# Moving the degree normalisation and the chunk-key preparation from the start of a pass to its last groups, and reordering the start of each pass

A Trainium2 kernel in raw Bass, reviewed for correctness before it was run.

## The reference

~~~python
import numpy as np
import jax
import jax.numpy as jnp
def _softmax(x, axis=-1):
    return jax.nn.softmax(x, axis=axis)
def _gelu(x):
    return jax.nn.gelu(x, approximate=True)
def _silu(x):
    return jax.nn.silu(x)
def _sigmoid(x):
    return jax.nn.sigmoid(x)
def _layernorm(x, axis=-1, eps=1e-05):
    m = jnp.mean(x, axis=axis, keepdims=True)
    v = jnp.var(x, axis=axis, keepdims=True)
    return (x - m) / jnp.sqrt(v + eps)
def _scatter_add(tgt, idx, src, axis=0):
    return tgt.at[idx].add(src)
def _segment_sum(src, seg, n):
    return jax.ops.segment_sum(src, seg, n)
kernel_name = 'mk_gnn_resnorm_d2_gnn_r32_5f3256'
def setup_inputs(seed: int=0):
    np.random.seed(seed)
    _w = jnp.asarray
    def _rec_inputs():
        import jax
        import jax.numpy as jnp
        _gk = jax.random.key(seed)
        x = -0.0003713 + 1 * jax.random.normal(jax.random.fold_in(_gk, 1), (3125, 128), jnp.float32)
        _s = jax.random.randint(jax.random.fold_in(_gk, 2), (50000,), 0, 3125, jnp.int32)
        _d = jax.random.randint(jax.random.fold_in(_gk, 3), (50000,), 0, 3125, jnp.int32)
        _loop = jnp.arange(3125, dtype=jnp.int32)
        src = jnp.concatenate([_s, _d, _loop])
        dst = jnp.concatenate([_d, _s, _loop])
        _o = jnp.argsort(dst, stable=True)
        src = src[_o]
        dst = dst[_o]
        edge_attr_32 = 0.000312547 + 1.00004 * jax.random.normal(jax.random.fold_in(_gk, 11), (103125, 32), jnp.float32)
        edge_weight = jax.random.uniform(jax.random.fold_in(_gk, 13), (103125,), jnp.float32, 0.0, 1)
        return (x, src, dst, edge_attr_32, edge_weight)
    x, src, dst, edge_attr_32, edge_weight = _rec_inputs()
    def _L0_gnn_setup():
        import jax, jax.numpy as jnp
        import numpy as np
        N = 3125
        E = 15625
        C_IN = 128
        C_OUT = 128
        C_EDGE = 32
        MESSAGE_STEPS = 2
        def _xavier(key, fan_in, fan_out):
            limit = float(np.sqrt(6.0 / (fan_in + fan_out)))
            return jax.random.uniform(key, (fan_in, fan_out), jnp.float32, -limit, limit)
        key = jax.random.key(seed)
        k = jax.random.split(key, 6)
        x = jax.random.normal(k[0], (N, C_IN), jnp.float32)
        edge_index = jax.random.randint(k[1], (2, E), 0, N, jnp.int64)
        edge_attr = jax.random.normal(k[2], (E, C_EDGE), jnp.float32)
        We1 = _xavier(k[3], 2 * C_IN + C_EDGE, C_OUT)
        be1 = jnp.zeros((C_OUT,), jnp.float32)
        We2 = _xavier(k[4], C_OUT, C_OUT)
        be2 = jnp.zeros((C_OUT,), jnp.float32)
        bias = jnp.zeros((C_OUT,), jnp.float32)
        return {'x': x, 'edge_index': edge_index, 'edge_attr': edge_attr, 'We1': We1, 'be1': be1, 'We2': We2, 'be2': be2, 'bias': bias}
    _L0_gnn_all = _L0_gnn_setup()
    _L0_gnn_in = {k: v for k, v in _L0_gnn_all.items() if k in ('We1', 'be1', 'We2', 'be2', 'bias')}
    del _L0_gnn_all
    def _L1_gnn_setup():
        import jax, jax.numpy as jnp
        import numpy as np
        N_NODES = 3125
        N_EDGES = 100000
        D = 128
        def gcn_conv(x, weight, bias, edge_index, edge_weight):
            n = x.shape[0]
            src, dst = (edge_index[0], edge_index[1])
            loop = jnp.arange(n, dtype=src.dtype)
            src = jnp.concatenate([src, loop])
            dst = jnp.concatenate([dst, loop])
            ew = jnp.concatenate([edge_weight, jnp.ones((n,), dtype=edge_weight.dtype)])
            deg = jax.ops.segment_sum(ew, dst, num_segments=n)
            dinv = jnp.where(deg > 0, jax.lax.rsqrt(jnp.where(deg > 0, deg, 1.0)), 0.0)
            norm = dinv[src] * ew * dinv[dst]
            h = x @ weight.T
            msg = h[src] * norm[:, None]
            out = jax.ops.segment_sum(msg, dst, num_segments=n)
            return out + bias
        key = jax.random.key(seed)
        k1, k2, k3, k4, k5 = jax.random.split(key, 5)
        x = jax.random.normal(k1, (N_NODES, D), dtype=jnp.float32)
        weight = jax.random.normal(k2, (D, D), dtype=jnp.float32) * (1.0 / np.sqrt(D))
        bias = jax.random.normal(k3, (D,), dtype=jnp.float32) * 0.01
        edge_weight = jax.random.uniform(k4, (N_EDGES,), dtype=jnp.float32)
        edge_index = jax.random.randint(k5, (2, N_EDGES), 0, N_NODES, dtype=jnp.int64 if jax.config.jax_enable_x64 else jnp.int32)
        return {'x': x, 'weight': weight, 'bias': bias, 'edge_weight': edge_weight, 'edge_index': edge_index}
    _L1_gnn_all = _L1_gnn_setup()
    _L1_gnn_in = {k: v for k, v in _L1_gnn_all.items() if k in ('weight', 'bias')}
    del _L1_gnn_all
    return {'x': x, 'src': src, 'dst': dst, 'edge_attr_32': edge_attr_32, 'edge_weight': edge_weight, 'L0_gnn_We1': _L0_gnn_in['We1'], 'L0_gnn_be1': _L0_gnn_in['be1'], 'L0_gnn_We2': _L0_gnn_in['We2'], 'L0_gnn_be2': _L0_gnn_in['be2'], 'L0_gnn_bias': _L0_gnn_in['bias'], 'L1_gnn_weight': _L1_gnn_in['weight'], 'L1_gnn_bias': _L1_gnn_in['bias']}
def reference(x, src, dst, edge_attr_32, edge_weight, L0_gnn_We1, L0_gnn_be1, L0_gnn_We2, L0_gnn_be2, L0_gnn_bias, L1_gnn_weight, L1_gnn_bias):
    import jax
    import jax.numpy as jnp
    def _L0_gnn_ref(x, edge_index, edge_attr, We1, be1, We2, be2, bias):
        import jax, jax.numpy as jnp
        import numpy as np
        N = 3125
        E = 15625
        C_IN = 128
        C_OUT = 128
        C_EDGE = 32
        MESSAGE_STEPS = 2
        def _xavier(key, fan_in, fan_out):
            limit = float(np.sqrt(6.0 / (fan_in + fan_out)))
            return jax.random.uniform(key, (fan_in, fan_out), jnp.float32, -limit, limit)
        ei = edge_index[0]
        ej = edge_index[1]
        h = x
        for _ in range(MESSAGE_STEPS):
            h_i = h[ei]
            h_j = h[ej]
            edge_input = jnp.concatenate([h_i, h_j, edge_attr], axis=-1)
            m_ij = jax.nn.relu(edge_input @ We1 + be1) @ We2 + be2
            m = jax.ops.segment_sum(m_ij, ej, num_segments=N)
            h = h + m
        return h + bias
    def _L1_gnn_ref(x, weight, bias, edge_weight, edge_index):
        import jax, jax.numpy as jnp
        import numpy as np
        N_NODES = 3125
        N_EDGES = 100000
        D = 128
        def gcn_conv(x, weight, bias, edge_index, edge_weight):
            n = x.shape[0]
            src, dst = (edge_index[0], edge_index[1])
            loop = jnp.arange(n, dtype=src.dtype)
            src = jnp.concatenate([src, loop])
            dst = jnp.concatenate([dst, loop])
            ew = jnp.concatenate([edge_weight, jnp.ones((n,), dtype=edge_weight.dtype)])
            deg = jax.ops.segment_sum(ew, dst, num_segments=n)
            dinv = jnp.where(deg > 0, jax.lax.rsqrt(jnp.where(deg > 0, deg, 1.0)), 0.0)
            norm = dinv[src] * ew * dinv[dst]
            h = x @ weight.T
            msg = h[src] * norm[:, None]
            out = jax.ops.segment_sum(msg, dst, num_segments=n)
            return out + bias
        h = gcn_conv(x, weight, bias, edge_index, edge_weight)
        h = jax.nn.relu(h)
        h = h + x
        return h
    edge_index = jnp.stack([src, dst])
    x = _layernorm(x + _L0_gnn_ref(x, edge_index, edge_attr_32, L0_gnn_We1, L0_gnn_be1, L0_gnn_We2, L0_gnn_be2, L0_gnn_bias), axis=-1)
    x = _layernorm(x + _L1_gnn_ref(x, L1_gnn_weight, L1_gnn_bias, edge_weight, edge_index), axis=-1)
    return x
_drawn_inputs = setup_inputs
def setup_inputs(seed=0):
    import zlib
    import numpy as np
    out = dict(_drawn_inputs(seed))
    spreads = {'L0_gnn_be1': (0.0, 0.1), 'L0_gnn_be2': (0.0, 0.1), 'L0_gnn_bias': (0.0, 2.0)}
    factors = {'edge_weight': 21.334, 'L1_gnn_bias': 8.0}
    for name, (base, spread) in spreads.items():
        noise = np.random.default_rng([zlib.crc32(name.encode()), seed]).standard_normal(out[name].shape)
        drawn = base * np.exp(spread * noise) if base else spread * noise
        out[name] = jnp.asarray(drawn.astype(out[name].dtype))
    for name, factor in factors.items():
        out[name] = (out[name] * factor).astype(out[name].dtype)
    return out
~~~

## The kernel before

This version passed the check below.

Parts that the change does not touch are left out, as marked.

~~~python
import concourse.bass as bass
from concourse import mybir
from contextlib import ExitStack
P = 128
NODES = 3125
EDGES = 103125
CE = 32
TILES = 26
NPAD = TILES * P
CH = 8
HALF = CH // 2
GE = CH * P
NG = -(-EDGES // GE)
PAIRS = (NG - 1) // 2
W = 64
CW = 8
HI = -(-NODES // P)
MID = HI * P // 2
BATCHES = (NG - 5) // 4
OWN_AT = CH - 1
PARTS4 = [(0, 6), (6, 6), (12, 6), (18, 7)]
KEYS = HI * CW
NWIN = -(-NODES // W)
OFF = 8191
BLK = 2 * P
NBLK = NPAD // BLK
EPS = 1e-5
TURN = "EPPEPEP" * 2
SIZE = {"E": 2, "P": 1}
def groups_in(items):
    return sum(SIZE[kind] for kind in items)
TG = groups_in(TURN)
TURNS = NG // TG
E_TURN, P_TURN = TURN.count("E"), TURN.count("P")
E_LAST = E_TURN * TURNS
P_LAST = P_TURN * TURNS
E_LAG, P_LAG = 3, 2
QUADS = [(q, min(4, TILES - q)) for q in range(0, TILES, 4)]
PIECES = [(t, min(7, TILES - t)) for t in range(0, TILES, 7)]
OUT_ACT = [t for t in range(1, 20, 2)]
OUT_DVE = [t for t in range(TILES) if t not in OUT_ACT]
OUTS = [(0, 1), (1, 1), (2, 2)] + QUADS[1:]
FULL = NODES // P
REST = NODES - FULL * P
def build(nc, xT, src_g, src_em, src_row, dst_row, dst_em, w_em, eaT, We1, be1, We2, be2, bias0, W1T, bias1,
          out, p_dram, q_dram, z_dram, base_dram, span_dram, cbase_dram):
    f32, bf16, f16, i32 = mybir.dt.float32, mybir.dt.bfloat16, mybir.dt.float16, mybir.dt.int32
    ALU, ACT, AX = mybir.AluOpType, mybir.ActivationFunctionType, mybir.AxisListType
    ctx = ExitStack()
    with ctx:
        def sb(name, shape, dt=f32):
            return ctx.enter_context(nc.sbuf_tensor(name, shape, dt))
        def sem(name):
            return ctx.enter_context(nc.semaphore(name))
# ... lines 55 to 157 left out
        ps = ctx.enter_context(nc.psum_tensor("ps", [P, 8, 512], f32))
        def hot_bf(s):
            return hot[s][:, :, 1, :].bitcast(bf16)[:, :, 0:W]
        def ps_pre(s, h):
            return ps[:, 2 * s + h, :]
        def ps_agg(s):
            return ps[:, 4 + s, 0:W]
        def ps_cw(s):
            return ps[0:4, 4 + s, W:2 * W]
        ps_own = ps[:, 6, :]
        ps_ids = ps[:, 7, :].bitcast(f16)[:, 0:4 * P]
        const_in = sem("const_in")
        meta_in = sem("meta_in")
        grp_in = sem("grp_in")
        x_in = [sem(f"x_in{i}") for i in range(len(PIECES))]
        xs_in = sem("xs_in")
        wpq_in = sem("wpq_in")
        be1_in = sem("be1_in")
        base_out = sem("base_out")
        base_in = sem("base_in")
        pool_const = sem("pool_const")
        dve_const = sem("dve_const")
        bounds = sem("bounds")
        flag_ready = sem("flag_ready")
        rel_ready = sem("rel_ready")
# ... lines 183 to 278 left out
        USES = [PAIRS + 1, PAIRS]
        TAILS = [3 * USES[0] + 2, 3 * USES[1] + 2]
# ... lines 281 to 328 left out
        LAST_USE = 2 * (PAIRS + 1) + P_LAST // 2 + 1
        @block.sync
        def _(sp):
            sp.dma_start(dgrp, dst_row.rearrange("(g c p) -> g c p", c=CH, p=P)).then_inc(grp_in, 16)
            sp.dma_start(wpq[:, :, :], We1[0:2 * P, :].rearrange("(a f) n -> f a n", a=2)).then_inc(wpq_in, 16)
            for i in range(0, len(PIECES), 2):
                cols = slice(PIECES[i][0] * P, min(sum(PIECES[i]) * P, NODES))
                sp.dma_start(hT[:, cols], xT[:, cols]).then_inc(x_in[i], 16)
            sp.dma_start(be1_bc[:, :], be1.rearrange("(a n) -> a n", a=1).to_broadcast([P, P])).then_inc(be1_in, 16)
            sp.dma_start(dsts[:, :], dst_em).then_inc(meta_in, 16)
            sp.wait_ge(bounds, 10)
            sp.dma_start(base_dram.rearrange("(n a) -> n a", a=1), bint[:, :]).then_inc(base_out, 16)
            sp.dma_start(span_dram.rearrange("(n a) -> n a", a=2), spans[:, :]).then_inc(base_out, 16)
# ... lines 342 to 346 left out
            sp.dma_start(base_row[:, :], brow).then_inc(base_in, 16)
            sp.dma_start(base_bc[:, :], brow.to_broadcast([P, NG])).then_inc(base_in, 16)
            sp.dma_start(span_row[:, :], span_dram.rearrange("(a n) -> a n", a=1)).then_inc(base_in, 16)
            sp.dma_start(cbase, cbase_dram.rearrange("(a n) -> a n", a=1).to_broadcast([P, NG * CH])
# ... lines 351 to 356 left out
            for p in range(3):
# ... lines 358 to 377 left out
                with sp.If(fast == 1):
                    def load(g, s, k, j, q):
# ... lines 380 to 383 left out
                        row = dst_row[bass.ds(g * GE, GE)].rearrange("(a n) -> a n", a=1)
                        sp.dma_start(dbc[s][:, :], row.to_broadcast([W, GE])).then_inc(dbc_in[s], 16)
                        if old:
                            if first:
# ... lines 388 to 439 left out
        def _(pool):
# ... lines 441 to 450 left out
            pool.iota(row_id[:, :], pattern=[[P, HI]], base=-MID, channel_multiplier=1,
                      allow_small_or_imprecise_dtypes=True).then_inc(pool_const, 1)
            pool.memset(cw[:, :], 0.0).then_inc(pool_const, 1)
            pool.memset(aggT[:, :], 0.0).then_inc(pool_const, 1)
            pool.wait_ge(pool_const, 9)
# ... lines 456 to 509 left out
        def _(pe):
# ... lines 511 to 531 left out
            for p in range(3):
                if p < 2:
                    for a, copied, done in ((0, p_copied, p_mm), (1, q_copied, q_mm)):
                        for j in range(TILES // 2):
# ... lines 536 to 541 left out
                            for t in (2 * j, 2 * j + 1):
                                if a == 0 and p == 0 and t % PIECES[0][1] == 0:
                                    pe.wait_ge(x_in[t // PIECES[0][1]], 16)
                                mm = nc.tensor.matmul(ps[:, 4 * a + j % 4, (t % 2) * P:(t % 2 + 1) * P],
                                                      hT[:, t * P:(t + 1) * P], wpq[:, a, :], start=True, stop=True)
                            mm.then_inc(done, 1)
                    pe.wait_ge(p_copied, 13 * (p + 1))
                    pe.wait_ge(q_copied, 13 * (p + 1))
                if p == 0:
                    pe.wait_ge(flag_ready, 1)
                    fast = pe.value_load(flag[0:1, 0:1], min_val=0, max_val=1)
                    pe.wait_ge(const_in, 16 * 5)
                    pe.wait_ge(pool_const, 10)
                    pe.wait_ge(dve_const, 8)
                    for s in range(2):
                        pe.wait_ge(rhs_const[s], 16)
                if p == 1:
                    for t in range(TILES):
                        mm = nc.tensor.matmul(ps[:, 7, t:t + 1], cw[:, t * P:(t + 1) * P], parts[:, 0:1],
                                              start=True, stop=True)
                    mm.then_inc(deg_mm, 1)
                with pe.If(fast == 1):
                    def turn_ids(q):
                        for i in range(4):
                            col = own_ids[:, bass.ds(q * 4 + 3 + i, 1)].to_broadcast([P, P])
                            tr = nc.tensor.transpose(ps_ids[:, i * P:(i + 1) * P], col, ident16[:, :])
                        tr.then_inc(ids_turned, 1)
                    def own_part(j, q):
                        done = batch(p, q) * 4 + j
                        pe.wait_ge(shot_made, done + 1)
                        if j == 3 and not (type(q) is int and q == BATCHES - 1):
                            turn_ids(q + 1)
                        if j == 0:
# ... lines 575 to 580 left out
                        for t in range(t0, t0 + n):
                            for k in range(3):
                                mm = nc.tensor.matmul(ps_own, p_part[k][:, t, :],
                                                      shot[j % 2][:, t - t0, :, :].rearrange("p j e -> p (j e)"),
                                                      start=(t == 0 and k == 0), stop=(t == HI - 1 and k == 2))
                        mm.then_inc(own_mm, 1)
                    def products(g, s, k, j, q):
                        n = nth(p, g)
# ... lines 589 to 612 left out
                        sum_products(p, s, HALF, CH).then_inc(scat_mm, 1)
                    def step(g, s, k, j, q):
                        if q is not None:
                            own_part(j, q)
                        if type(g) is not int:
                            products(g + 1, 1 - s, k + s, (j + 1) % 4, q + 1 if j == 3 else q)
                        elif g < NG - 1:
                            products(g + 1, 1 - s, k + s, (g + 2) % 4, (g + 2) // 4)
                        sums(g, s)
                    def adjacency(q, m, first):
                        n = q * 2 + m
                        for b in range(CH // 2):
                            if b % 2 == 0:
                                pe.wait_ge(ehot_made, 2 * n + b // 2 + 1)
                            if not (first and m == 0):
                                pe.wait_ge(adj_copied, (n - 1) * (CH // 2) + b + 1)
                            for c in (2 * b, 2 * b + 1):
                                mm = nc.tensor.matmul(ps[:, b, (c % 2) * KEYS:(c % 2 + 1) * KEYS],
                                                      low[m][:, c, :], khot[m][:, c, :], start=True, stop=True)
                            mm.then_inc(adj_mm, 1)
                    def block_sums(q, slot, first):
                        pe.wait_ge(adj_copied, (q + 1) * CH)
                        if not first:
                            pe.wait_ge(part_copied, q)
                        for t in range(HI):
                            mm = nc.tensor.matmul(ps[:, 6, 0:P], blocks[slot][:, t, :], node_b[:, t, :],
                                                  start=(t == 0), stop=(t == HI - 1))
                        mm.then_inc(part_mm, 1)
                    def merge_sums(q, slot, added):
                        pe.wait_ge(part_copied, q + 1)
# ... lines 643 to 647 left out
                    def scatter3(m, slot, i, at, added):
                        for h in range(2):
                            pe.wait_ge(rows_in[slot][h], rows_of3(h, i, at) if at is not None else
                                       rows_before3(slot, h) + 16 * HALF * (P_LAST // 2 + 1))
                        pe.wait_ge(photw_made, m + 1)
# ... lines 653 to 655 left out
                    def step3(i, at, g, n):
                        r = TURN[:at].count(TURN[at])
                        start = type(i) is int
                        if TURN[at] == "P":
                            scatter3(n, r % 2, i, at, None if start and r < 2 else adds(i, at))
                            return
                        adjacency(n, 0, start and r == 0)
                        if not (start and r < 2):
                            merge_sums(n - 2, (r + 1) % 3, None if start and r == 2 else adds(i, at))
                        if not (start and r < 1):
                            block_sums(n - 1, (r + 1) % 2, start and r == 1)
                        adjacency(n, 1, False)
                    if p < 2:
                        if p == 0:
                            pe.wait_ge(ids_kept, 2)
                        else:
                            pe.wait_ge(dchain, 1)
                        turn_ids(0)
                        products(0, 0, 1, 1, 0)
                        own_part(0, 0)
                        groups(pe, step)
                    else:
                        turns(pe, step3)
                        done = TG * TURNS - 2 * E_LAG - P_LAG
                        merge_sums(E_LAST - 2, (E_LAST - 2) % 3, done + 2)
                        block_sums(E_LAST - 1, 1, False)
                        merge_sums(E_LAST - 1, (E_LAST - 1) % 3, done + 6)
                        scatter3(P_LAST, 0, None, None, done + 3)
                with pe.Else():
                    with pe.Fori(0, NG) as g:
                        n = nth(p, g)
                        if p < 2:
                            pe.wait_ge(g_lhs, n + 1)
                            pe.wait_ge(g_ea, 16 * (n + 1))
                            pe.wait_ge(g_qw, 16 * (n + 1))
                            for h in range(2):
                                last = pre_products(0, h)
                            last.then_inc(g_pre, 1)
                            pe.wait_ge(g_relu, n + 1)
# ... lines 695 to 715 left out
                if p == 1:
                    pe.wait_ge(agg_clear, 3)
                    pe.wait_ge(dchain, 1)
                    for b in range(NBLK + 2):
                        if b < NBLK:
# ... lines 721 to 746 left out
            for q, (t0, n) in enumerate(QUADS):
                if q >= 4:
                    pe.wait_ge(y_scaled, QUADS[q - 4][0] + QUADS[q - 4][1])
                for t in range(t0, t0 + n):
                    mm = nc.tensor.matmul(ps[:, q % 4, (t - t0) * P:(t - t0 + 1) * P],
                                          aggT[:, t * P:(t + 1) * P], w1t[:, :], start=True, stop=True)
                mm.then_inc(y_mm, 1)
        @block.scalar
        def _(act):
# ... lines 756 to 762 left out
            for p in range(3):
                if p < 2:
# ... lines 765 to 776 left out
                    if p == 0:
                        act.wait_ge(flag_ready, 1)
                        fast = act.value_load(flag[0:1, 0:1], min_val=0, max_val=1)
                    if p == 0:
                        act.wait_ge(meta_in, 48)
                        for k in range(3):
                            if k:
                                act.wait_ge(w_split, 2 * k)
                            split_weight(k)
                    else:
                        act.wait_ge(dchain, 3)
                        nc.scalar.activation(dtmp[:, :], dtmp[:, :], ACT.Sqrt).then_inc(ln_std, 1)
                    with act.If(fast == 1):
                        def one_hots(g, s, k):
                            n = nth(p, g)
                            act.wait_ge(dbc_in[s], 16 * used(p, s, k))
                            if again(p, g):
                                act.wait_ge(pre_mm, 2 * (n - 1))
                            nc.scalar.activation(lhs[s][0:W, :], dbc[s][:, :], ACT.Abs,
# ... lines 796 to 807 left out
                            added = gathered(g)
                            act.wait_ge(pre_added, 2 * n + 1)
                            m = msg[s][:, 0:HALF, :]
                            nc.scalar.activation(m, m, ACT.Relu).then_inc(relu_done, 1)
                            act.wait_ge(pre_added, 2 * n + 2)
                            if added < CH:
                                nc.scalar.activation(msg[s][:, added, :], ps_pre(s, 1)[:, (added % HALF) * P:], ACT.Relu)
                            m = msg[s][:, HALF:added, :]
                            nc.scalar.activation(m, m, ACT.Relu).then_inc(relu_done, 1)
                        for q, (t0, n) in enumerate(QUADS):
                            n = min(n, HI - t0)
                            nc.scalar.copy(p_part[0][:, t0:t0 + n, :], node_a[:, t0:t0 + n, :]).then_inc(part_cut, 1)
                        for q, (t0, n) in enumerate(QUADS):
                            n = min(n, HI - t0)
                            act.wait_ge(part_left, 2 * len(QUADS) * p + q + 1)
                            nc.scalar.copy(p_part[1][:, t0:t0 + n, :], rest[:, t0:t0 + n, :]).then_inc(part_cut, 1)
                        act.wait_ge(rel_ready, 2)
                        one_hots(0, 0, 1)
                        groups(act, relu)
                    with act.Else():
                        with act.Fori(0, NG) as g:
                            act.wait_ge(g_add, 2 * nth(p, g) + 2)
                            nc.scalar.activation(msg[0][:, :, :], msg[0][:, :, :], ACT.Relu).then_inc(g_relu, 1)
                if p == 1:
                    act.wait_ge(p_out, 2 * 16 * len(QUADS))
                    for q, (t0, n) in enumerate(QUADS):
                        act.wait_ge(u_tr, q + 1)
                        nc.scalar.copy(node_a[:, t0:t0 + n, :],
                                       ps[:, q % 4, 0:n * P].rearrange("p (t f) -> p t f", f=P)).then_inc(u_copied, 1)
                    act.wait_ge(ln_var, TILES)
                    nc.scalar.activation(std[:, :], mv[:, :, 1], ACT.Sqrt, bias=eps[:, 0:1]).then_inc(ln_std, 1)
# ... lines 839 to 843 left out
                    for q, (t0, n) in enumerate(QUADS):
                        act.wait_ge(z_tr, q + 1)
                        nc.scalar.copy(aggT[:, t0 * P:(t0 + n) * P], ps[:, q % 4, 0:n * P]).then_inc(z_copied, 1)
            def twice_x():
                act.wait_ge(ln_scale, 4)
# ... lines 849 to 851 left out
            with act.If(fast == 1):
                def copy_block(q, m, slot, first):
                    if not first:
                        act.wait_ge(part_mm, q - 1)
                    for b in range(CH // 2):
                        act.wait_ge(adj_mm, (q * 2 + m) * (CH // 2) + b + 1)
                        k = (m * CH + 2 * b) * CW
                        nc.scalar.copy(blocks[slot][:, :, k:k + 2 * CW].rearrange("p t (c j) -> p c t j", c=2),
                                       ps[:, b, 0:2 * KEYS].rearrange("p (c t j) -> p c t j", c=2, t=HI)
                                       ).then_inc(adj_copied, 1)
                def copy_sums(q, first):
                    act.wait_ge(part_mm, q + 1)
                    if not first:
                        act.wait_ge(merge_mm, q)
                    nc.scalar.copy(part[:, :], ps[:, 6, 0:P]).then_inc(part_copied, 1)
                def step3(i, at, g, n):
                    r = TURN[:at].count(TURN[at])
# ... lines 869 to 901 left out
        def _(dve):
            V = nc.vector
            V.memset(hT[:, NODES:NPAD], 0.0).then_inc(dve_const, 1)
            V.memset(be2_row[:, :], 0.0).then_inc(dve_const, 1)
            V.memset(parts[:, :], 1.0).then_inc(dve_const, 1)
            dve.wait_ge(dve_const, 3)
            V.memset(parts[0:1, :], 0.0).then_inc(dve_const, 1)
            V.memset(ones[:, :], 1.0).then_inc(dve_const, 1)
            V.memset(eps[:, :], EPS).then_inc(dve_const, 1)
            for s in range(2):
# ... lines 912 to 914 left out
            dve.wait_ge(grp_in, 16)
            V.tensor_reduce(cmin[:, :], dgrp, AX.X, ALU.min).then_inc(bounds, 1)
            V.scalar_tensor_tensor(dreal, dgrp, float(NODES), dgrp, ALU.is_lt, ALU.mult
                                   ).then_inc(bounds, 1)
            dve.wait_ge(bounds, 2)
            V.tensor_reduce(cmax[:, :], dreal, AX.X, ALU.max).then_inc(bounds, 1)
            V.tensor_reduce(bmin[:, :], cmin[:, :], AX.X, ALU.min).then_inc(bounds, 1)
            V.tensor_copy(cint[:, :], cmin[:, :]).then_inc(bounds, 1)
            dve.wait_ge(bounds, 5)
            V.tensor_reduce(bmax[:, :], cmax[:, :], AX.X, ALU.max).then_inc(bounds, 1)
            V.tensor_tensor(cspan[:, :], cmax[:, :], cmin[:, :], ALU.subtract).then_inc(bounds, 1)
            V.tensor_copy(bint[:, :], bmin[:, :]).then_inc(bounds, 1)
            dve.wait_ge(bounds, 8)
            V.tensor_tensor(spans[:, 0:1], bmax[:, :], bmin[:, :], ALU.subtract).then_inc(bounds, 1)
            V.tensor_reduce(spans[:, 1:2], cspan[:, :], AX.X, ALU.max).then_inc(bounds, 1)
            def flags():
                dve.wait_ge(base_in, 64)
                V.tensor_reduce(span_max[:, :], span_row[:, :].rearrange("a (n k) -> a k n", k=2), AX.X, ALU.max
                                ).then_inc(bounds, 1)
                dve.wait_ge(bounds, 11)
                V.tensor_single_scalar(fits[:, 0:1], span_max[:, 0:1], float(W), ALU.is_lt).then_inc(bounds, 1)
                V.tensor_single_scalar(fits[:, 1:2], span_max[:, 1:2], float(CW), ALU.is_lt).then_inc(bounds, 1)
                dve.wait_ge(bounds, 13)
                V.tensor_tensor(flag[:, :], fits[:, 0:1], fits[:, 1:2], ALU.mult).then_inc(flag_ready, 1)
            def chunk_keys():
                V.tensor_single_scalar(src_hi, srcs, 7, ALU.arith_shift_right).then_inc(chunk_ready, 1)
                V.tensor_single_scalar(srcs, srcs, P - 1, ALU.bitwise_and).then_inc(chunk_ready, 1)
                V.tensor_tensor(key[:, :], dsts[:, :], cbase, ALU.subtract).then_inc(chunk_ready, 1)
                V.tensor_scalar(lane_hi[:, :], lane[:, :], CH * CW - 1, CW.bit_length() - 1, ALU.bitwise_and,
                                ALU.arith_shift_right).then_inc(chunk_ready, 1)
                V.tensor_single_scalar(lane_lo[:, :], lane[:, :], CW - 1, ALU.bitwise_and).then_inc(chunk_ready, 1)
                dve.wait_ge(chunk_ready, 5)
                V.tensor_copy(lo[:, :], srcs).then_inc(chunk_ready, 1)
                V.scalar_tensor_tensor(key[:, :], src_hi, float(CW), key[:, :], ALU.mult, ALU.add
                                       ).then_inc(chunk_ready, 1)
                V.tensor_copy(lane_hif[:, :], lane_hi[:, :]).then_inc(chunk_ready, 1)
                V.tensor_copy(lane_lof[:, :], lane_lo[:, :]).then_inc(chunk_ready, 1)
                dve.wait_ge(chunk_ready, 9)
                V.tensor_scalar(mine[:, :], iota_row[:, 0:CH], lane_hif[:, 0:1], None, ALU.is_equal
                                ).then_inc(chunk_ready, 1)
                dve.wait_ge(chunk_ready, 10)
                V.tensor_tensor(picked.rearrange("r (g c) -> r g c", c=CH), cbase.rearrange("r (g c) -> r g c", c=CH),
                                mine[:, :].unsqueeze(1).to_broadcast([P, NG, CH]), ALU.mult).then_inc(chunk_ready, 1)
                dve.wait_ge(chunk_ready, 11)
                V.tensor_reduce(mcol[:, :], picked.rearrange("r (g c) -> r g c", c=CH), AX.X, ALU.add
                                ).then_inc(chunk_ready, 1)
                dve.wait_ge(chunk_ready, 12)
# ... lines 962 to 970 left out
            def weigh(s, g):
                return V.tensor_tensor(hot[s][:, :, 1, :], hot[s][:, :, 0, :],
                                       ws[:, bass.ds(g * CH, CH)].unsqueeze(2).to_broadcast([P, CH, W]), ALU.mult)
            def join():
                dve.wait_ge(m_added, NBLK)
                dve.wait_ge(cb_added, NBLK)
                V.scalar_tensor_tensor(xTs[:, :], hT[:, :], bias0_col[:, 0:1], xTs[:, :], ALU.add, ALU.add
                                       ).then_inc(x_joined, 1)
                dve.wait_ge(ln_std, 1)
                V.reciprocal(dtmp[:, :], dtmp[:, :]).then_inc(dchain, 1)
                dve.wait_ge(dchain, 4)
                V.tensor_tensor(dinv[:, :], dtmp[:, :], dmask[:, :], ALU.mult).then_inc(dchain, 1)
            def fast_steps(eng, scatter_hots, table_parts, vector_step, add_window, p):
                scatter_hots(0, 0)
# ... lines 985 to 998 left out
            for p in range(3):
                if p < 2:
# ... lines 1001 to 1010 left out
                    if p == 0:
# ... lines 1012 to 1014 left out
                        V.tensor_scalar(base_p[:, :], base_bc[:, :], iota_col[:, 0:1], None, ALU.add
                                        ).then_inc(rel_ready, 1)
                        dve.wait_ge(meta_in, 48)
                        V.tensor_tensor(drel[:, :].rearrange("p (g c) -> p g c", c=CH),
                                        dsts[:, :].rearrange("p (g c) -> p g c", c=CH),
                                        base_bc[:, :].unsqueeze(2).to_broadcast([P, NG, CH]), ALU.subtract
                                        ).then_inc(rel_ready, 1)
                    if p == 0:
                        V.tensor_scalar(own_ids[:, :].unsqueeze(2),
                                        srcs.rearrange("r (g c) -> r g c", c=CH)[:, :, OWN_AT:], float(MID), None,
                                        ALU.subtract).then_inc(ids_kept, 1)
                        V.tensor_copy(ident16[:, :], ident[:, :]).then_inc(ids_kept, 1)
                        weight_left(0)
                        weight_left(1)
                        dve.wait_ge(w_kept, 3)
                        dve.wait_ge(rel_ready, 2)
                        dve.wait_ge(dve_const, 8)
                        dve.wait_ge(const_in, 16 * 5)
                    else:
                        dve.wait_ge(deg_mm, 1)
                        V.tensor_scalar_add(deg[:, :], ps[:, 7, 0:TILES], 1.0).then_inc(dchain, 1)
                        dve.wait_ge(dchain, 1)
                        V.tensor_single_scalar(dmask[:, :], deg[:, :], 0.0, ALU.is_gt).then_inc(dchain, 1)
                        dve.wait_ge(dchain, 2)
                        V.tensor_copy(dtmp[:, :], ones[:, 0:1].to_broadcast([P, TILES])).then_inc(bounds, 1)
                        dve.wait_ge(bounds, 14)
                        V.copy_predicated(dtmp[:, :], dmask[:, :].bitcast(mybir.dt.uint32), deg[:, :]
                                          ).then_inc(dchain, 1)
                        dve.wait_ge(agg_clear, 2)
                with dve.If(fast == 1):
                    def add_window(g, s):
                        n = nth(p, g)
                        dve.sem_inc(passed, 1)
                        b = dve.value_load(base_row[0:1, bass.ds(g, 1)], min_val=0, max_val=NODES - 1)
                        dve.wait_ge(scat_mm, n + 1)
                        if p == 0:
                            c = cw[:, bass.ds(b, W)]
                            V.tensor_tensor(c, c, ps_cw(s), ALU.add)
                        a = aggT[:, bass.ds(b, W)]
# ... lines 1054 to 1062 left out
                    def table_parts():
# ... lines 1064 to 1078 left out
                        own_hots(1, 0)
                    def own_hots(j, q):
                        done = batch(p, q) * 4 + j
                        if j == 0:
                            dve.wait_ge(ids_turned, batch(p, q) + 1)
                        if not (p == 0 and type(q) is int and q == 0 and j < 2):
                            dve.wait_ge(own_mm, done - 1)
                        t0, n = PARTS4[j]
                        for t in range(t0, t0 + n):
                            last = V.tensor_scalar(shot[j % 2][:, t - t0, :, :].rearrange("p j e -> p (j e)"), ps_ids,
                                                   row_id[:, t:t + 1], None, ALU.is_equal)
                        last.then_inc(shot_made, 1)
                    def vector_step(g, s, k, j, q):
                        n = nth(p, g)
                        more = type(g) is not int or g < NG - 1
                        if q is not None and j < 3:
                            own_hots(j + 1, q)
                        elif q is not None and not (type(q) is int and q == BATCHES - 1):
                            own_hots(0, q + 1)
                        if again(p, g):
                            dve.wait_ge(scat_mm, n - 1)
                        for h in range(2):
                            dve.wait_ge(rows_in[s][h], rows_of(p, s, h, g, k))
                            dve.wait_ge(pre_mm, 2 * n + h + 1)
                            c0, c1 = h * HALF, min((h + 1) * HALF, gathered(g))
                            V.tensor_tensor(msg[s][:, c0:c1, :],
                                            ps_pre(s, h)[:, 0:(c1 - c0) * P].rearrange("p (c f) -> p c f", f=P),
                                            gat[s][:, c0:c1, :], ALU.add).then_inc(pre_added, 1)
                        if type(g) is not int or g > 0:
                            if again(p, g):
                                dve.wait_ge(agg_added, n - 1)
                            add_window(g - 1, 1 - s)
                        if more:
                            scatter_hots(g + 1, 1 - s)
                        if type(g) is int and g == 1:
                            (chunk_keys if p == 0 else join)()
                    def add_sums(kind, g, n, bank, before):
                        if before is None:
                            dve.wait_ge(z_copied, len(QUADS))
                        for m in range(SIZE[kind]):
                            dve.sem_inc(passed, 1)
                            b = dve.value_load(base_row[0:1, bass.ds(g + m, 1)], min_val=0, max_val=NODES - 1)
                            dve.wait_ge(merge_mm if kind == "E" else pscat_mm, n + 1)
                            if before is not None or m > 0:
                                dve.wait_ge(sums_added, m if before is None else before + m)
                            a = aggT[:, bass.ds(b, W)]
                            V.tensor_tensor(a, a, ps[:, bank, m * W:(m + 1) * W], ALU.add).then_inc(sums_added, 1)
                    def e_hots(g, q, m, first):
                        if not first:
                            dve.wait_ge(adj_mm, ((q - 1) * 2 + m + 1) * (CH // 2))
                        for c in range(CH):
# ... lines 1130 to 1133 left out
                            if c % HALF == HALF - 1:
                                last.then_inc(ehot_made, 1)
                    def e_windows(g, q, slot, first):
                        if not first:
                            dve.wait_ge(merge_mm, q - 2)
# ... lines 1139 to 1144 left out
                        last.then_inc(mrg_made, 1)
                    def p_hots(g, m, slot, first):
                        if not first:
                            dve.wait_ge(pscat_mm, m - 1)
# ... lines 1149 to 1185 left out
                        dve.wait_ge(sums_added, done)
                    if p < 2:
                        fast_steps(dve, scatter_hots, table_parts, vector_step, add_window, p)
                    V.memset(scratch[:, :], 0.0).then_inc(agg_clear, 1)
                with dve.Else():
                    if p == 2:
                        dve.wait_ge(z_copied, len(QUADS))
                        twice_x()
                    if p == 1:
                        join()
                    if p == 0:
                        chunk_keys()
                        V.memset(lhs[0][0:W, :], 0.0).then_inc(g_group, 1)
                    with dve.Fori(0, NG) as g:
                        n = nth(p, g)
                        dve.wait_ge(g_group, n + 1)
                        if p < 2:
                            V.tensor_single_scalar(idxd[:, :], dsts[:, bass.ds(g * CH, CH)], float(NPAD - 1),
                                                   ALU.min).then_inc(g_idxd, 1)
                            V.memset(iota_win[:, :], 0.0).then_inc(g_lhs, 1)
                            dve.wait_ge(g_rows, 16 * CH * (n + 1))
                            dve.wait_ge(g_pre, n + 1)
                            V.tensor_tensor(msg[0][:, :, :], ps[:, 0:2, :].rearrange("p h (c f) -> p (h c) f", f=P),
                                            gat[0][:, :, :], ALU.add).then_inc(g_add, 1)
                            dve.wait_ge(g_rowsq, 16 * CH * (n + 1))
# ... lines 1211 to 1232 left out
                if p == 0:
                    dve.wait_ge(xs_in, 16)
                    dve.wait_ge(chunk_ready, 14)
                    for b in range(NBLK):
                        cols = slice(b * BLK, (b + 1) * BLK)
                        dve.wait_ge(cb_mm, b + 1)
                        V.tensor_tensor(xTs[:, cols], ps[:, b % 4, 0:BLK], xTs[:, cols], ALU.add).then_inc(cb_added, 1)
                        dve.wait_ge(m_mm, b + 1)
                        dve.wait_ge(cb_added, b + 1)
                        V.tensor_tensor(hT[:, cols], ps[:, 4 + b % 4, 0:BLK], xTs[:, cols], ALU.add
                                        ).then_inc(m_added, 1)
                if p == 1:
# ... lines 1245 to 1263 left out
                    dve.wait_ge(ln_rstd, 1)
                    dve.wait_ge(dchain, 5)
                    dve.wait_ge(ln_var, TILES)
                    V.tensor_tensor(zscale[:, :], rstd[:, :], dinv[:, :], ALU.mult).then_inc(ln_scale, 1)
# ... lines 1268 to 1281 left out
            for q, (t0, n) in enumerate(QUADS):
                y = node_a[:, t0:t0 + n, :]
                dve.wait_ge(y_scaled, t0 + n)
                V.tensor_tensor(y, y, bias1_bc[:, :].unsqueeze(1).to_broadcast([P, n, P]), ALU.add).then_inc(y_made, 1)
                dve.wait_ge(y_made, 2 * q + 1)
                V.scalar_tensor_tensor(y, y, 0.0, x1[:, t0:t0 + n, :], ALU.max, ALU.add).then_inc(y_made, 1)
# ... lines 1288 to 1302 left out
def kernel(**inputs):
# ... lines 1304 to 1325 left out
    args = {n: nc.dram_tensor(n, a.shape, mybir.dt.from_np(a.dtype), kind="ExternalInput").ap()
            for n, a in arrays.items()}
    out = nc.dram_tensor("out", (NODES, P), f32, kind="ExternalOutput").ap()
    scratch = {n: nc.dram_tensor(n, (NPAD, P), f32, kind="Internal").ap() for n in ("p_dram", "q_dram", "z_dram")}
    build(nc, out=out, base_dram=nc.dram_tensor("base_dram", (NG,), i32, kind="Internal").ap(),
          cbase_dram=nc.dram_tensor("cbase_dram", (NG * CH,), i32, kind="Internal").ap(),
          span_dram=nc.dram_tensor("span_dram", (2 * NG,), f32, kind="Internal").ap(), **scratch, **args)
# ... lines 1333 to 1335 left out
~~~

## The change

The change shortens the serial start of the second pass. The degree matmuls, the inverse square root and the join with the residual now run among the last statically unrolled groups, where the one-hot work for the own table has ended and VectorE has room. To make this possible the degree column sums move out of the bank that holds the turned ids into spare columns of bank 4. The chunk keys for the third pass are split in two and move to the end of the first pass. In the second pass ScalarE builds its first one-hots earlier, and VectorE does group 0 before the next own one-hots.

~~~diff
--- before.py
+++ after.py
@@ -17,8 +17,9 @@
 HI = -(-NODES // P)
 MID = HI * P // 2
 BATCHES = (NG - 5) // 4
 OWN_AT = CH - 1
+DEG_AT = 4 * BATCHES - 3
 PARTS4 = [(0, 6), (6, 6), (12, 6), (18, 7)]
 KEYS = HI * CW
 NWIN = -(-NODES // W)
 OFF = 8191
@@ -164,8 +165,9 @@
             return ps[:, 4 + s, 0:W]
         def ps_cw(s):
             return ps[0:4, 4 + s, W:2 * W]
         ps_own = ps[:, 6, :]
+        ps_deg = ps[:, 4, P:P + TILES]
         ps_ids = ps[:, 7, :].bitcast(f16)[:, 0:4 * P]
         const_in = sem("const_in")
         meta_in = sem("meta_in")
         grp_in = sem("grp_in")
@@ -554,11 +556,11 @@
                     pe.wait_ge(pool_const, 10)
                     pe.wait_ge(dve_const, 8)
                     for s in range(2):
                         pe.wait_ge(rhs_const[s], 16)
-                if p == 1:
+                def degree_products():
                     for t in range(TILES):
-                        mm = nc.tensor.matmul(ps[:, 7, t:t + 1], cw[:, t * P:(t + 1) * P], parts[:, 0:1],
+                        mm = nc.tensor.matmul(ps_deg[:, t:t + 1], cw[:, t * P:(t + 1) * P], parts[:, 0:1],
                                               start=True, stop=True)
                     mm.then_inc(deg_mm, 1)
                 with pe.If(fast == 1):
                     def turn_ids(q):
@@ -618,8 +620,10 @@
                             products(g + 1, 1 - s, k + s, (j + 1) % 4, q + 1 if j == 3 else q)
                         elif g < NG - 1:
                             products(g + 1, 1 - s, k + s, (g + 2) % 4, (g + 2) // 4)
                         sums(g, s)
+                        if p == 1 and type(g) is int and g == DEG_AT:
+                            degree_products()
                     def adjacency(q, m, first):
                         n = q * 2 + m
                         for b in range(CH // 2):
                             if b % 2 == 0:
@@ -667,10 +671,8 @@
                         adjacency(n, 1, False)
                     if p < 2:
                         if p == 0:
                             pe.wait_ge(ids_kept, 2)
-                        else:
-                            pe.wait_ge(dchain, 1)
                         turn_ids(0)
                         products(0, 0, 1, 1, 0)
                         own_part(0, 0)
                         groups(pe, step)
@@ -681,8 +683,10 @@
                         block_sums(E_LAST - 1, 1, False)
                         merge_sums(E_LAST - 1, (E_LAST - 1) % 3, done + 6)
                         scatter3(P_LAST, 0, None, None, done + 3)
                 with pe.Else():
+                    if p == 1:
+                        degree_products()
                     with pe.Fori(0, NG) as g:
                         n = nth(p, g)
                         if p < 2:
                             pe.wait_ge(g_lhs, n + 1)
@@ -782,9 +786,9 @@
                         for k in range(3):
                             if k:
                                 act.wait_ge(w_split, 2 * k)
                             split_weight(k)
-                    else:
+                    def degree_roots():
                         act.wait_ge(dchain, 3)
                         nc.scalar.activation(dtmp[:, :], dtmp[:, :], ACT.Sqrt).then_inc(ln_std, 1)
                     with act.If(fast == 1):
                         def one_hots(g, s, k):
@@ -813,19 +817,26 @@
                             if added < CH:
                                 nc.scalar.activation(msg[s][:, added, :], ps_pre(s, 1)[:, (added % HALF) * P:], ACT.Relu)
                             m = msg[s][:, HALF:added, :]
                             nc.scalar.activation(m, m, ACT.Relu).then_inc(relu_done, 1)
+                            if p == 1 and type(g) is int and g == DEG_AT + 2:
+                                degree_roots()
                         for q, (t0, n) in enumerate(QUADS):
                             n = min(n, HI - t0)
                             nc.scalar.copy(p_part[0][:, t0:t0 + n, :], node_a[:, t0:t0 + n, :]).then_inc(part_cut, 1)
+                        if p == 1:
+                            one_hots(0, 0, 1)
                         for q, (t0, n) in enumerate(QUADS):
                             n = min(n, HI - t0)
                             act.wait_ge(part_left, 2 * len(QUADS) * p + q + 1)
                             nc.scalar.copy(p_part[1][:, t0:t0 + n, :], rest[:, t0:t0 + n, :]).then_inc(part_cut, 1)
-                        act.wait_ge(rel_ready, 2)
-                        one_hots(0, 0, 1)
+                        if p == 0:
+                            act.wait_ge(rel_ready, 2)
+                            one_hots(0, 0, 1)
                         groups(act, relu)
                     with act.Else():
+                        if p == 1:
+                            degree_roots()
                         with act.Fori(0, NG) as g:
                             act.wait_ge(g_add, 2 * nth(p, g) + 2)
                             nc.scalar.activation(msg[0][:, :, :], msg[0][:, :, :], ACT.Relu).then_inc(g_relu, 1)
                 if p == 1:
@@ -935,9 +946,9 @@
                 V.tensor_single_scalar(fits[:, 0:1], span_max[:, 0:1], float(W), ALU.is_lt).then_inc(bounds, 1)
                 V.tensor_single_scalar(fits[:, 1:2], span_max[:, 1:2], float(CW), ALU.is_lt).then_inc(bounds, 1)
                 dve.wait_ge(bounds, 13)
                 V.tensor_tensor(flag[:, :], fits[:, 0:1], fits[:, 1:2], ALU.mult).then_inc(flag_ready, 1)
-            def chunk_keys():
+            def chunk_lanes():
                 V.tensor_single_scalar(src_hi, srcs, 7, ALU.arith_shift_right).then_inc(chunk_ready, 1)
                 V.tensor_single_scalar(srcs, srcs, P - 1, ALU.bitwise_and).then_inc(chunk_ready, 1)
                 V.tensor_tensor(key[:, :], dsts[:, :], cbase, ALU.subtract).then_inc(chunk_ready, 1)
                 V.tensor_scalar(lane_hi[:, :], lane[:, :], CH * CW - 1, CW.bit_length() - 1, ALU.bitwise_and,
@@ -948,8 +959,9 @@
                 V.scalar_tensor_tensor(key[:, :], src_hi, float(CW), key[:, :], ALU.mult, ALU.add
                                        ).then_inc(chunk_ready, 1)
                 V.tensor_copy(lane_hif[:, :], lane_hi[:, :]).then_inc(chunk_ready, 1)
                 V.tensor_copy(lane_lof[:, :], lane_lo[:, :]).then_inc(chunk_ready, 1)
+            def chunk_columns():
                 dve.wait_ge(chunk_ready, 9)
                 V.tensor_scalar(mine[:, :], iota_row[:, 0:CH], lane_hif[:, 0:1], None, ALU.is_equal
                                 ).then_inc(chunk_ready, 1)
                 dve.wait_ge(chunk_ready, 10)
@@ -1030,18 +1042,19 @@
                         dve.wait_ge(rel_ready, 2)
                         dve.wait_ge(dve_const, 8)
                         dve.wait_ge(const_in, 16 * 5)
                     else:
-                        dve.wait_ge(deg_mm, 1)
-                        V.tensor_scalar_add(deg[:, :], ps[:, 7, 0:TILES], 1.0).then_inc(dchain, 1)
-                        dve.wait_ge(dchain, 1)
-                        V.tensor_single_scalar(dmask[:, :], deg[:, :], 0.0, ALU.is_gt).then_inc(dchain, 1)
-                        dve.wait_ge(dchain, 2)
-                        V.tensor_copy(dtmp[:, :], ones[:, 0:1].to_broadcast([P, TILES])).then_inc(bounds, 1)
-                        dve.wait_ge(bounds, 14)
-                        V.copy_predicated(dtmp[:, :], dmask[:, :].bitcast(mybir.dt.uint32), deg[:, :]
-                                          ).then_inc(dchain, 1)
                         dve.wait_ge(agg_clear, 2)
+                def degrees():
+                    dve.wait_ge(deg_mm, 1)
+                    V.tensor_scalar_add(deg[:, :], ps_deg, 1.0).then_inc(dchain, 1)
+                    dve.wait_ge(dchain, 1)
+                    V.tensor_single_scalar(dmask[:, :], deg[:, :], 0.0, ALU.is_gt).then_inc(dchain, 1)
+                    dve.wait_ge(dchain, 2)
+                    V.tensor_copy(dtmp[:, :], ones[:, 0:1].to_broadcast([P, TILES])).then_inc(bounds, 1)
+                    dve.wait_ge(bounds, 14)
+                    V.copy_predicated(dtmp[:, :], dmask[:, :].bitcast(mybir.dt.uint32), deg[:, :]
+                                      ).then_inc(dchain, 1)
                 with dve.If(fast == 1):
                     def add_window(g, s):
                         n = nth(p, g)
                         dve.sem_inc(passed, 1)
@@ -1090,9 +1103,12 @@
                         last.then_inc(shot_made, 1)
                     def vector_step(g, s, k, j, q):
                         n = nth(p, g)
                         more = type(g) is not int or g < NG - 1
-                        if q is not None and j < 3:
+                        first = type(g) is int and g == 0
+                        if first:
+                            pass
+                        elif q is not None and j < 3:
                             own_hots(j + 1, q)
                         elif q is not None and not (type(q) is int and q == BATCHES - 1):
                             own_hots(0, q + 1)
                         if again(p, g):
@@ -1109,10 +1125,18 @@
                                 dve.wait_ge(agg_added, n - 1)
                             add_window(g - 1, 1 - s)
                         if more:
                             scatter_hots(g + 1, 1 - s)
-                        if type(g) is int and g == 1:
-                            (chunk_keys if p == 0 else join)()
+                        if first:
+                            own_hots(j + 1, q)
+                        if p == 0 and type(g) is int and g == DEG_AT + 2:
+                            chunk_lanes()
+                        if p == 0 and type(g) is int and g == DEG_AT + 3:
+                            chunk_columns()
+                        if p == 1 and type(g) is int and g == DEG_AT + 1:
+                            degrees()
+                        if p == 1 and type(g) is int and g == DEG_AT + 3:
+                            join()
                     def add_sums(kind, g, n, bank, before):
                         if before is None:
                             dve.wait_ge(z_copied, len(QUADS))
                         for m in range(SIZE[kind]):
@@ -1191,11 +1215,13 @@
                     if p == 2:
                         dve.wait_ge(z_copied, len(QUADS))
                         twice_x()
                     if p == 1:
+                        degrees()
                         join()
                     if p == 0:
-                        chunk_keys()
+                        chunk_lanes()
+                        chunk_columns()
                         V.memset(lhs[0][0:W, :], 0.0).then_inc(g_group, 1)
                     with dve.Fori(0, NG) as g:
                         n = nth(p, g)
                         dve.wait_ge(g_group, n + 1)
~~~

## The check

The check is the build for the chip, then a run in the instruction-level simulator with its race detector on. The run must end, and the outputs must be finite and agree with the reference within bounds. The ways it can end:

A. it passes
B. a data race: two accesses to the same memory (SBUF, PSUM or DRAM) that nothing orders, a PSUM bank conflict among them
C. a semaphore race: a wait that different increments can meet, or an increment or clear that is not ordered with a wait and can change what the wait sees
D. deadlock or hang: instructions wait on each other for ever, whether the build finds the cycle, the simulator stops, or the run times out
E. NaN or inf turns up in an output or on the way
F. wrong values: finite, but they differ from the reference by more than the check allows
G. a read of memory that was never written or still holds another tile's data, or an access out of bounds
H. the build refuses the kernel: no space, an operand or instruction that the hardware rules do not allow, or a check of the builder such as low-precision accumulation
I. the chip stops the program with an error

## The review, before the run

**Numbers.** `NG` = 101, `BATCHES` = 24 and `DEG_AT` = 93. From `products(0, 0, 1, 1, 0)`, group g carries j = (g+1)%4 and q = (g+1)//4. Groups 91 to 94 therefore belong to q = 23. The test `type(q) is int and q == BATCHES - 1` implies that this batch is peeled, so 93 to 96 should be plain ints and each moved call is emitted once. `groups` itself is not shown.

**Least trusted: bank 4.** `ps_deg = ps[:, 4, P:P + TILES]` lies in the bank of `ps_agg(0)`, which is `ps[:, 4, 0:W]`. The columns are disjoint but the bank and all four quadrants are shared. The Trainium skill's PSUM page says a TensorE write and a VectorE read of one bank and quadrant collide even at disjoint columns.

1. PE runs `degree_products()` right after `sums(93, 1)`. Bank 4 still holds the sums of group 92.
   - VectorE reads them in `add_window(92, 0)`, inside `vector_step(93)`, after the two `pre_added` increments of group 93.
   - `sums(93)` needs the relu of group 93, which follows those increments and not `add_window(92)`. The reuse wait for slot 1 should reach only `add_window(91)`.
   - `degree_products` has no wait of its own.
2. VectorE reads `ps_deg` in `degrees()`, at the end of `vector_step(94)`. PE goes on to `sums(94, 0)`, which writes bank 4.
   - That needs the relu of group 94 and `add_window(92)`. The `pre_added` increments that the relu waits for and `add_window(92)` both precede `degrees()` in VectorE's stream.
   - No visible PE wait on `dchain` comes before it. The old code had one, `pe.wait_ge(dchain, 1)`, before reusing the bank. It is gone from the start of the pass and was not placed before `sums(94)`.

The bytes are disjoint and `start=True` clears bits, not data, so the values survive. In time, the first pair is probably about a microsecond apart. The second may come close when gathers pace the loop. A detector that orders PSUM by bank finds both pairs unordered; one that looks only at bytes finds neither. Lines 589 to 612, which hold the waits of `sums`, are hidden.

**Semaphore counts.**
- `dchain`: `degrees` makes 1, 2, 3; ScalarE waits for 3; `join` makes 4, waits for 4, makes 5. Safe.
- `bounds`: 13 after `flags()`, and the `dtmp` copy makes 14. Safe.
- `ln_std`: `degree_roots` runs after the relu of group 95 and `join` after group 96, so there is no cycle.
- `chunk_ready`: `chunk_lanes` makes 9, `chunk_columns` waits for 9, and the 14 is awaited after the loop. Safe on VectorE. A hidden early wait in another queue could hang.

**Start of pass 1.**
- `turn_ids(0)` writes bank 7. The wait on `q_copied` at 13*(p+1) clears its earlier readers. Safe.
- The early `one_hots(0, 0, 1)` waits for `dbc_in`. The table copies before it should order it after the last products of pass 0. `rel_ready` was already met in pass 0.
- In group 0, `own_hots(2, 0)` moves to the end of the step. PE needs it only in `own_part(2, 0)` of step 1, after `sums(0)`. No cycle.

**Lifetimes.** `cw` is written only in pass 0 and still holds its sums at group 93. `srcs` is masked later than before, and `own_ids` was taken earlier. `cbase`, `picked` and `src_hi` look like views, and `cbase` must now live through pass 0. The rotating buffers were already in use at group 1, so a new clash is unlikely. `hT` and `xTs` must stay put until group 96 of pass 1; hidden users of `x_joined` are a small risk.

**Slow path.** `degree_products` comes before the loop. Group 0's scatter depends on `g_add`, which follows `degrees()` on VectorE. Safe.

**Numerics.** The arithmetic is unchanged.

Chances: A 36, B 50, C 2, D 6, E 1, F 2, G 1, H 1, I 1.

Forecast: B.

## The result

The version failed with a data race.

~~~text
PsumBankConflict: PSUM bank conflict (core 0): PE WRITE(ps) and the earlier DVE READ(ps) both use PSUM bank 4, partitions 0-31, and nothing orders them: the earlier instruction is DVE instruction #2408 and engine PE is only synchronized with DVE instructions through #2407. Two engines may not access one 2048-byte PSUM bank within the same 32-partition quadrant at the same time, reads included and whether or not their bytes overlap (here partitions 0-127 on DVE and 0-127 on PE): the bank is one single-ported RAM per partition and the hardware does not arbitrate. On trn2 the NEFF runs to completion and NRT reports TRAINIUM_NC_ERROR_TYPE_PSUM_COLLISION (NRT_EXEC_COMPLETED_WITH_ERR, code 1004), a colliding read can return corrupted data and a colliding Activation or DVE write is mostly dropped; measured for every pairing of a PE write, an Activation read or write and a DVE read or write in one block, clean across quadrants and across banks. Order the two with a semaphore wait, or put them on different banks. (neuron-cc's scheduler fences such pairs, in a pass concourse does not run; Tile serializes the accesses to each PSUM bank.)
Prior Instruction I-9360 : DVE TensorTensor out=[dt.float32@aggT_set:R[DVE_tmp_9363][[3328, 128], [1, 64]]] in=[dt.float32@aggT_set:R[DVE_tmp_9363][[3328, 128], [1, 64]], dt.float32@ps_set+2048:[[4096, 128], [1, 64]]] op=AluOpType.add  update:S[agg_added]++1
Current Instruction I-4783 :  PE Matmult out=[dt.float32@ps_set+2176:[[4096, 128], [1, 1]]] in=[dt.float32@parts_set:[[1, 4], [1, 1]], dt.float32@cw_set:[[3328, 4], [1, 128]]] start_tensor_calc=True stop_tensor_calc=True tile_size=(32, 128) tile_position=(0, 0) 
~~~

## The repair

A later version passed the same check. Against the failing version:

~~~diff
--- before.py
+++ after.py
@@ -12,19 +12,19 @@
 GE = CH * P
 NG = -(-EDGES // GE)
 PAIRS = (NG - 1) // 2
 W = 64
 CW = 8
 HI = -(-NODES // P)
 MID = HI * P // 2
 BATCHES = (NG - 5) // 4
 OWN_AT = CH - 1
-DEG_AT = 4 * BATCHES - 3
+DEG_AT = 4 * BATCHES - 2
 PARTS4 = [(0, 6), (6, 6), (12, 6), (18, 7)]
 KEYS = HI * CW
 NWIN = -(-NODES // W)
 OFF = 8191
 BLK = 2 * P
 NBLK = NPAD // BLK
 EPS = 1e-5
 TURN = "EPPEPEP" * 2
 SIZE = {"E": 2, "P": 1}
@@ -160,19 +160,19 @@
         def hot_bf(s):
             return hot[s][:, :, 1, :].bitcast(bf16)[:, :, 0:W]
         def ps_pre(s, h):
             return ps[:, 2 * s + h, :]
         def ps_agg(s):
             return ps[:, 4 + s, 0:W]
         def ps_cw(s):
             return ps[0:4, 4 + s, W:2 * W]
         ps_own = ps[:, 6, :]
-        ps_deg = ps[:, 4, P:P + TILES]
+        ps_deg = ps[:, 7, 0:TILES]
         ps_ids = ps[:, 7, :].bitcast(f16)[:, 0:4 * P]
         const_in = sem("const_in")
         meta_in = sem("meta_in")
         grp_in = sem("grp_in")
         x_in = [sem(f"x_in{i}") for i in range(len(PIECES))]
         xs_in = sem("xs_in")
         wpq_in = sem("wpq_in")
         be1_in = sem("be1_in")
         base_out = sem("base_out")
~~~

## Which parts matter

Each of these was run through the same check:

- only the part of the repair at lines 21 to 21 (from `DEG_AT = 4 * BATCHES - 3`) of the failing version: failed with a data race ("PsumBankConflict: PSUM bank conflict (core 0): DVE READ(ps) and the earlier PE WRITE(ps) both use PSUM bank 4, partitions 0-31, and nothing orders them: the earlier instruction is PE instruction #8073 and engine DVE is only synchronized with PE instructions through #8063. Two engines may not access one 2048-byte PSUM bank within the same 32-partition quadrant at the same time, reads included and whether or not their bytes overlap (here partitions 0-127 on PE and 0-127 on DVE): the bank is one single-ported RAM per partition and the hardware does not arbi")
- only the part of the repair at lines 169 to 169 (from `ps_deg = ps[:, 4, P:P + TILES]`) of the failing version: passed the check

## Why

**The fault.** The change puts the degree columns in a bank that the rolling window sums already use:

`ps_deg = ps[:, 4, P:P + TILES]`, beside `ps_agg(s)`, which is `ps[:, 4 + s, 0:W]`.

The columns differ, 128 to 153 against 0 to 63. The bank and its quadrants are the same. Nothing orders the new PE writes with VectorE's pending read of that bank.

**The two instructions.** The PE output starts at `ps_set+2176` = 4·512 + 128. That is column 0 of `ps_deg`, so it is the first matmul of `degree_products()`. The VectorE input starts at `ps_set+2048`, 64 wide, and the instruction increments `agg_added`. That is an `add_window` on slot 0.

**The trip.** Group 0 has slot 0 and every step passes `1 - s`, so the slot is g mod 2. `DEG_AT` = 4·24 − 3 = 93.
- PE runs `sums(93, 1)`, which writes bank 5, and then the degree matmuls, which write bank 4 with no wait of their own.
- VectorE, in `vector_step(93)`, makes both `pre_added` increments and only then calls `add_window(g - 1, 1 - s)`, which is `add_window(92, 0)`, the reader of bank 4.
- The visible waits in ScalarE's relu of group 93 are on `pre_added`; its first lines are left out. By these waits PE can reach `degree_products()` while that read is still pending.

This fits "only synchronized with DVE instructions through #2407", with the read at #2408. The waits inside `sums` are left out above, so the link from relu to `sums` is inferred.

`DEG_AT` is used only in code of the fast branch, and changing it alone changed the message. That shows the run takes the fast branch.

**What cures it.** The run of parts decides. Line 169 alone, `ps_deg = ps[:, 7, 0:TILES]`, passed.

Bank 7 holds the turned ids, whose visible VectorE readers are `own_hots`. Group g has j = (g+1)%4 and q = (g+1)//4, so group 93 has j = 2, q = 23. `vector_step(93)` starts with `own_hots(3, 23)`, the last one of the pass. It stands before the `pre_added` increments of group 93. A PE that has passed `sums(93)` is therefore already ordered after it. The last `turn_ids`, for batch 23, was issued by PE itself at group 90. This is a real ordering through semaphores, so the repair is a cure and does not merely silence the check.

**What does not.** `DEG_AT = 4 * BATCHES - 2` alone still fails, with the roles exchanged: a VectorE read of bank 4 after an unordered PE write. At group 94, PE writes bank 4 in `sums(94, 0)` and then again in the degree matmuls. In the next step `add_window(94, 0)` waits for `scat_mm`, which covers the sums and not the matmuls behind them. VectorE was synchronized through PE #8063, and the write is #8073, ten later. Moving by one group exposes another read of bank 4, by the code that of `add_window(94, 0)`; the message as printed is cut before it names the instructions.

With the bank moved, the shift is not needed. At group 94 `own_part(3, 23)` waits on `shot_made` for `own_hots(3, 23)`, so the order there rests on a direct wait. That is margin and no part of the cure.

**Not settled.** Whether `degrees()` reading bank 4 would also have conflicted with `sums(94, 0)` in the failing version: no message shows it. A wait on `agg_added` before `degree_products()` with the bank kept at 4 is not run, and would not cover that second pair.

## On a chip

Yes, potentially: the Trainium skill's page "PSUM — Partial Sum Buffer" measures a TensorE write against a VectorE read of one bank and quadrant as a collision even at disjoint columns, with error status 1004 and mostly wrong data in the read. Here that read feeds `aggT`, so its sums could be corrupted. Whether the two accesses would actually overlap in time on a chip is not shown.

## The review in hindsight

The forecast was right, and for the right reason. The deciding step was to compare banks rather than columns and then ask what PE had waited for: "`sums(93)` needs the relu of group 93, which follows those increments and not `add_window(92)`." The tool names that kind of pair, an `add_window` read on slot 0 followed by the first degree matmul.

Two places are weaker. "In time, the first pair is probably about a microsecond apart" rests on no line and no measurement. The hedge "one that looks only at bytes finds neither" went with a chance of 36 for A, although the check counts a PSUM bank conflict as a data race and the page cited earlier in the same section says that disjoint columns collide.

The second suspected pair, `degrees()` against `sums(94, 0)`, has been neither confirmed nor refuted by any run.

## What to carry to other kernels

When a PSUM result moves to spare columns of another bank, list every engine that touches that bank and quadrant and find what orders each access by another engine with the new one; disjoint columns do not help. A wait in a pipelined loop reaches no further than what the awaited instruction is itself ordered after, through its queue and its own waits, so check which side of that increment the bank's reader stands on. Moving the work by one trip can just exchange one unordered access for another, as the run with only `DEG_AT` changed shows. Prefer a bank whose earlier accesses by other engines are already ordered before the new write, and check the bank's next users against the read of the new result.
